# A change to a kernel

A Trainium2 kernel in raw Bass for eight cores. Each change is traced through the code before it is run; then its result is given, and at the end why.

## The inputs

The reference program's inputs, by name, type and shape, before any split over the cores:

~~~text
dense_ctx: float32 [1024, 16]
ids: int32 [1024, 39]
tbl_0: float32 [1000, 32]
tbl_1: float32 [1250, 32]
tbl_2: float32 [1000, 32]
tbl_3: float32 [1250, 32]
tbl_4: float32 [1000, 32]
tbl_5: float32 [1250, 32]
tbl_6: float32 [12500, 32]
tbl_7: float32 [1000, 32]
tbl_8: float32 [12500, 32]
tbl_9: float32 [12500, 32]
tbl_10: float32 [12500, 32]
tbl_11: float32 [125000, 32]
tbl_12: float32 [1250, 32]
tbl_13: float32 [1000, 32]
tbl_14: float32 [12500, 32]
tbl_15: float32 [125000, 32]
tbl_16: float32 [1250, 32]
tbl_17: float32 [1250, 32]
tbl_18: float32 [125000, 32]
tbl_19: float32 [12500, 32]
tbl_20: float32 [125000, 32]
tbl_21: float32 [125000, 32]
tbl_22: float32 [12500, 32]
tbl_23: float32 [12500, 32]
tbl_24: float32 [1250, 32]
tbl_25: float32 [1000, 32]
tbl_26: float32 [125000, 32]
tbl_27: float32 [12500, 32]
tbl_28: float32 [12500, 32]
tbl_29: float32 [12500, 32]
tbl_30: float32 [1000, 32]
tbl_31: float32 [1250, 32]
tbl_32: float32 [1000, 32]
tbl_33: float32 [1000, 32]
tbl_34: float32 [12500, 32]
tbl_35: float32 [1250, 32]
tbl_36: float32 [12500, 32]
tbl_37: float32 [1250, 32]
tbl_38: float32 [12500, 32]
W_top1: float32 [208, 512]
b_top1: float32 [512]
W_top2: float32 [512, 256]
b_top2: float32 [256]
W_top3: float32 [256, 1]
L0_rec_W1: float32 [1521, 128]
L0_rec_W2: float32 [2496, 128]
~~~

## The kernel

This version passes the check below. Lines that stand in the diff are not repeated here, as marked.

~~~python
from contextlib import ExitStack
import numpy as np
import concourse.bass as bass
from concourse import mybir
# ... lines 5 to 10 stand in the diff
B = B_ALL // CORES
K1, K2 = 128, 128
H = K1 // 2
DENSE = 16
TOP1, TOP2 = 512, 256
P = 128
Q = P // D
R = 4
BLOCK = Q * R
NBLK = B // BLOCK
NB = R * P
A = P // BLOCK
GATHERS = -(-F // A)
FPAD = GATHERS * A
PARTS = 3
PF = PARTS * FPAD
GROUPS = 3
GF = GROUPS * F
SHIFTS = [4, 3]
# ... lines 30 to 70 stand in the diff
            return ctx.enter_context(nc.sbuf_tensor(name, shape, dt))
        def pb(name, shape):
            return ctx.enter_context(nc.psum_tensor(name, shape, F32))
        def sem(name):
            return ctx.enter_context(nc.semaphore(name))
        ids_raw = sb("ids_raw", [P, NBLK + 1, GATHERS], mybir.dt.int32)
        idx = sb("idx", [P, NBLK, GATHERS], mybir.dt.int32)
# ... lines 78 to 135 stand in the diff
        parts_ready = sem("parts_ready")
        xt_in_psum = sem("xt_in_psum")
# ... lines 138 to 146 stand in the diff
        h1_turned = sem("h1_turned")
        h1_ready = sem("h1_ready")
# ... lines 149 to 370 stand in the diff
        def _(pe):
# ... lines 372 to 499 stand in the diff
    nc = bacc.Bacc("TRN2", target_bir_lowering=False, num_devices=1)
    per_core = [{} for _ in range(CORES)]
    def give(name, a, split=False):
        whole = None if split else np.ascontiguousarray(a)
        for core, arrays in enumerate(per_core):
            arrays[name] = np.ascontiguousarray(a[core]) if split else whole
        a = per_core[0][name]
        return nc.dram_tensor(name, a.shape, mybir.dt.from_np(a.dtype), kind="ExternalInput").ap()
    tables = [np.asarray(inputs[f"tbl_{f}"]) for f in range(F)]
    fields = np.minimum(np.arange(FPAD), F - 1)
    ids = np.asarray(inputs["ids"])[:, fields].reshape(CORES, NBLK, Q, R, GATHERS, A)
    ids = ids.transpose(0, 2, 3, 5, 1, 4).reshape(CORES, P, NBLK, GATHERS)
    start = np.concatenate([[0], np.cumsum([len(t) for t in tables])]).astype(np.int32)[fields]
    start = np.tile(start.reshape(GATHERS, A).T, (BLOCK, 1))
    ids = np.concatenate([ids, np.broadcast_to(start[None, :, None], (CORES, P, 1, GATHERS))], axis=2)
    w1 = np.asarray(inputs["L0_rec_W1"]).reshape(F, F, K1)
    forward = np.zeros((GF, CHUNKS, H), w1.dtype)
    mirrored = np.zeros((GF, CHUNKS, H), w1.dtype)
    for p in range(RIGHTS):
        for s in range(SHIFTS[p]):
            i, j = pair_fields(p, s)
            forward[:, chunk(s, p)], mirrored[:, chunk(s, p)] = w1[i, j, 0:H], w1[j, i, 0:H]
    forward[(GROUPS - 1) * F:, chunk(0, RIGHTS - 1)] = 0
    mirrored[(GROUPS - 1) * F:, chunk(0, RIGHTS - 1)] = 0
    w2 = np.asarray(inputs["L0_rec_W2"]).reshape(F, H, K2)
    w2_rows = np.zeros((P, I2, K2), w2.dtype)
    for odd in range(2):
        steps = len(range(odd, F, 2))
        w2_rows[odd * H:(odd + 1) * H, :steps] = w2[odd::2].transpose(1, 0, 2)
    kept = np.zeros((2, P, KEPT_STEPS, K1 - H), w1.dtype)
    for at, n, i in kept_places():
        kept[0, at:at + i + 1, n] = w1[i, :i + 1, H:]
        kept[1, at:at + i, n] = w1[:i, i, H:]
    out = nc.dram_tensor("out", (B, 1), F32, kind="ExternalOutput").ap()
    dlrm_tower(
        nc, give("ids", ids, split=True), give("table", np.concatenate(tables)),
        give("one_hot", one_hot()), give("identity", np.eye(P, dtype=np.float32)),
        give("w1_pairs", forward), give("w1_mirrored", mirrored),
        give("w1_kept", kept[0]), give("w1_kept_mirrored", kept[1]), give("w2", w2_rows),
        give("w_top1", np.asarray(inputs["W_top1"])),
        give("b_top1", np.asarray(inputs["b_top1"]).reshape(M1, P).T),
        give("w_top2", np.asarray(inputs["W_top2"]).reshape(M1, P, TOP2).transpose(1, 0, 2)),
        give("b_top2", np.asarray(inputs["b_top2"]).reshape(M2, P).T),
        give("w_top3", np.asarray(inputs["W_top3"]).reshape(M2, P).T),
        give("dense_t", np.asarray(inputs["dense_ctx"]).reshape(CORES, B, DENSE).transpose(0, 2, 1), split=True), out)
    results = run_bass_kernel_spmd(nc, per_core, core_ids=list(range(CORES))).results
    return np.concatenate([results[core]["out"] for core in range(CORES)], axis=0)
~~~

## The check

Each version is built for the chip and then run in the instruction-level simulator with its race detector on. The run must end, and the outputs must be finite and agree with the reference within bounds. A version can fail by a data race, a semaphore race, a deadlock, NaN or inf, wrong values, a read of memory that it has not written, or a refusal by the build. The simulator fills memory that was never written with NaN and refuses most reads of bytes that still belong to an earlier tile.

## Change 1, to the kernel above

~~~diff
--- before.py
+++ after.py
@@ -5,6 +5,7 @@
 from concourse.alu_op_type import AluOpType as ALU
 F32 = mybir.dt.float32
 BF16 = mybir.dt.bfloat16
+U16 = mybir.dt.uint16
 ACT = mybir.ActivationFunctionType
 CORES = 8
 B_ALL, F, D = 1024, 39, 32
@@ -30,41 +31,43 @@
 RIGHTS = len(SHIFTS)
 LEFTS = max(SHIFTS)
 CHUNKS = sum(SHIFTS)
-SHIFT_ROWS = 120
 HALF = NB // 2
 QF = Q * F
 GRAM = H + F
-DIAGS = 3
 RUNS = 2
 RRUN = R // RUNS
 I2 = -(-F // 2)
-LOW = D
-LOW_STEPS = LOW // 4
-HIGH_STEPS = -(-(F - LOW) // 2)
-KEPT_STEPS = LOW_STEPS + HIGH_STEPS
-KEPT_WAIT = 7
+KEPT_STEPS = I2
 M1, M2 = TOP1 // P, TOP2 // P
-EARLY = 2
 PIECES = [(0, GATHERS - 1), (GATHERS - 1, GATHERS)]
+UNITS = [(0, 1), (2, 3), (4, 5), (6,), (7,)]
+LEFT_BANKS = 3
+PROD_SLOTS = 4
+DIAGS = 4
+LEAD = 3
+ONE = 0x3F80
+def unit_of(n):
+    return next(u for u, blocks in enumerate(UNITS) if n in blocks)
 def partners(s):
     return sum(s < n for n in SHIFTS)
 def chunk(s, p):
     return sum(partners(t) for t in range(s)) + p
+def shift_of(c):
+    return next(s for s in range(LEFTS) if c < chunk(s, partners(s)))
 def pair_fields(p, s):
     g, i = np.divmod(np.arange(GF), F)
     return (i + s) % F, (i + CHUNKS * g + sum(SHIFTS[:p + 1]) - 1) % F
 def kept_places():
-    low = [(LOW * (i % 4), i // 4, i) for i in range(LOW)]
-    high = [(H * ((i - LOW) % 2), LOW_STEPS + (i - LOW) // 2, i) for i in range(LOW, F)]
-    return low + high
+    return [(H * (i % 2), i // 2, i) for i in range(F)]
 def one_hot():
-    out = np.zeros((PF, 1 + RIGHTS, P), np.float32)
-    arrays = [np.arange(P) % F] + [pair_fields(p, 0)[1] for p in range(RIGHTS)]
+    out = np.zeros((P, LEFTS + RIGHTS + 1, P), np.uint16)
+    arrays = [pair_fields(0, s)[0] for s in range(LEFTS)] + [pair_fields(p, 0)[1] for p in range(RIGHTS)]
     for n, field in enumerate(arrays):
         for part in range(PARTS):
-            out[part * FPAD + field, n, np.arange(len(field))] = 1.0
+            out[part * FPAD + field, n, np.arange(GF)] = ONE
+    out[np.arange(P), LEFTS + RIGHTS, np.arange(P)] = ONE
     return out
-def dlrm_tower(nc, ids, table, one_hot_sel, identity, w1_pairs, w1_mirrored, w1_kept, w1_kept_mirrored,
+def dlrm_tower(nc, ids, table, one_hot_bits, identity, w1_pairs, w1_mirrored, w1_kept, w1_kept_mirrored,
                w2, w_top1, b_top1, w_top2, b_top2, w_top3, dense_t, out):
     with ExitStack() as ctx:
         def sb(name, shape, dt=F32):
@@ -78,58 +81,64 @@
         rows = sb("rows", [P, NBLK, GATHERS, D])
         xh = sb("xh", [P, NBLK, R, H + PF])
         xt = sb("xt", [PF, 2, NB], BF16)
-        left = sb("left", [P, 2, LEFTS, NB])
-        prod = sb("prod", [GF, 2, CHUNKS, NB])
-        h1t = sb("h1t", [P, 2, HALF])
+        right = sb("right", [P, 2, RIGHTS, NB])
+        prod = sb("prod", [GF, PROD_SLOTS, CHUNKS, NB])
+        h1t = sb("h1t", [P, 2, NB])
         xdiag = sb("xdiag", [P, DIAGS, R, Q, F])
         gh = sb("gh", [P, I2, NBLK, Q, R])
         gx = sb("gx", [P, KEPT_STEPS, NBLK, Q, R])
-        sel = sb("sel", [PF, 1 + RIGHTS, P], BF16)
+        bits = sb("bits", [P, LEFTS + RIGHTS + 1, P], U16)
         ident = sb("ident", [P, P])
-        ident_b = sb("ident_b", [P, P], BF16)
         w1s = sb("w1s", [GF, CHUNKS, H])
+        w1a = sb("w1a", [GF, CHUNKS, H])
+        w1b = sb("w1b", [GF, CHUNKS, H])
         w2s = sb("w2s", [P, I2, K2])
         w1k = sb("w1k", [P, KEPT_STEPS, K1 - H])
         w1k_a = sb("w1k_a", [P, KEPT_STEPS, K1 - H])
         w1k_b = sb("w1k_b", [P, KEPT_STEPS, K1 - H])
-        wt1a = sb("wt1a", [K2, TOP1])
-        wt1b = sb("wt1b", [H + DENSE, TOP1])
+        wt1_2 = sb("wt1_2", [K2, TOP1])
+        wt1_1 = sb("wt1_1", [P, TOP1])
+        wt1_d = sb("wt1_d", [DENSE, TOP1])
         wt2 = sb("wt2", [P, M1, TOP2])
         wt3 = sb("wt3", [P, M2])
         bt1 = sb("bt1", [P, M1])
         bt2 = sb("bt2", [P, M2])
-        z2 = sb("z2", [K2, B])
-        z1 = sb("z1", [H + DENSE, B])
+        dense = sb("dense", [DENSE, B])
+        z = sb("z", [P, 2, B])
         t1 = sb("t1", [P, M1, B])
         t2 = sb("t2", [P, M2, B])
         y = sb("y", [1, B])
-        sel_raw = sb("sel_raw", [PF, 1 + RIGHTS, P])
-        w1a = sb("w1a", [GF, CHUNKS, H])
-        w1b = sb("w1b", [GF, CHUNKS, H])
-        ps_right = pb("ps_right", [P, 2, RIGHTS, NB])
-        ps_main = pb("ps_main", [P, 2, NB])
-        ps_left = pb("ps_left", [P, NB])
+        ps_left = pb("ps_left", [P, LEFT_BANKS, NB])
+        ps_turn = pb("ps_turn", [P, NB])
+        ps_main = pb("ps_main", [P, NB])
+        ps_h1 = pb("ps_h1", [P, NB])
         ps_gram = pb("ps_gram", [P, NB])
-        ps_xt = ps_left[:].bitcast(BF16)[0:PF, 0:NB]
+        ps_z = pb("ps_z", [P, NB])
+        ps_xt = ps_turn[:].bitcast(BF16)[0:PF, 0:NB]
         high = xh[:].bitcast(BF16)[:, :, :, 2 * H + 1::2]
-        banks = ps_right[:].rearrange("p s r n -> p (s r) n")
-        NBANKS = 2 * RIGHTS
-        gram_banks = [ps_left, ps_gram]
-        def gram_of(k):
-            src = gram_banks[k][:, 0:RRUN * QF].rearrange("j (r q i) -> j i q r", r=RRUN, q=Q)
-            return src, slice(k * RRUN, (k + 1) * RRUN)
+        picks = bits[:].bitcast(BF16)
+        ident_b = picks[:, LEFTS + RIGHTS, :]
+        z2_at, z1_at = slice(0, B), slice(B, 2 * B)
+        top1_bank = [ps_left[:, m, 0:B] for m in range(LEFT_BANKS)] + [ps_main[:, 0:B]]
+        top2_bank = [ps_turn[:, 0:B], ps_gram[:, 0:B]]
+        def gram_bank(v):
+            return ps_gram if v % 2 == 0 else ps_h1
+        def gram_of(v):
+            src = gram_bank(v)[:, 0:RRUN * QF].rearrange("j (r q i) -> j i q r", r=RRUN, q=Q)
+            n, k = divmod(v, RUNS)
+            return src, n, slice(k * RRUN, (k + 1) * RRUN)
         ids_in = sem("ids_in")
-        consts_in = sem("consts_in")
+        bits_in = sem("bits_in")
+        w1_in = sem("w1_in")
+        ident_in = sem("ident_in")
         weights_in = sem("weights_in")
         idx_ready = sem("idx_ready")
         gathered = [[sem(f"gathered{n}_{piece}") for piece in range(len(PIECES))] for n in range(NBLK)]
         out_done = sem("out_done")
         diag_zeroed = sem("diag_zeroed")
-        sel_ready = sem("sel_ready")
-        ident_ready = sem("ident_ready")
+        gx_zeroed = sem("gx_zeroed")
         w1_added = sem("w1_added")
         w1_ready = sem("w1_ready")
-        gx_zeroed = sem("gx_zeroed")
         w1k_ready = sem("w1k_ready")
         x_turned = sem("x_turned")
         rest_ready = sem("rest_ready")
@@ -138,9 +147,8 @@
         xt_ready = sem("xt_ready")
         diag_ready = sem("diag_ready")
         left_in_psum = sem("left_in_psum")
-        left_ready = sem("left_ready")
-        shifted = [[sem(f"shifted{n}_{s}") for s in range(LEFTS)] for n in range(2)]
         right_in_psum = sem("right_in_psum")
+        right_ready = sem("right_ready")
         prod_ready = sem("prod_ready")
         prod_used = sem("prod_used")
         h1t_ready = sem("h1t_ready")
@@ -149,222 +157,235 @@
         gram_full = sem("gram_full")
         gh_ready = sem("gh_ready")
         gx_ready = sem("gx_ready")
-        bank_full = sem("bank_full")
-        bank_read = sem("bank_read")
+        z_full = sem("z_full")
+        z2_ready = sem("z2_ready")
+        z1_ready = sem("z1_ready")
+        top_full = sem("top_full")
+        by_act = sem("by_act")
+        by_dve = sem("by_dve")
+        y_ready = sem("y_ready")
         block = ctx.enter_context(nc.Block())
-        order = ([("sum2",), ("kept",)] + [("top1", m) for m in range(M1)] + [("top2", m) for m in range(M2)]
-                 + [("top3", 0)])
-        use = {what: n for n, what in enumerate(order)}
-        bank = {what: banks[:, n % NBANKS] for what, n in use.items()}
-        bank["kept",] = ps_main[:, NBLK % 2]
-        fourth = [slice(n * I2 // 4, (n + 1) * I2 // 4) for n in range(4)]
-        weights = [(w2s[:, fourth[0]], w2[:, fourth[0]]), (bt1[:], b_top1),
-                   (w2s[:, fourth[1]], w2[:, fourth[1]]), (bt2[:], b_top2),
-                   (w2s[:, fourth[2]], w2[:, fourth[2]]), (wt3[:], w_top3),
-                   (w2s[:, fourth[3]], w2[:, fourth[3]]), (z1[H:], dense_t),
-                   (w1k_a[:], w1_kept), (wt1b[0:H], w_top1[0:H]),
-                   (w1k_b[:], w1_kept_mirrored), (wt1b[H:], w_top1[H + K2:]),
-                   (wt1a[:], w_top1[H:H + K2]), (wt2[:], w_top2)]
-        PER_BLOCK = 2
+        weights = [(w2s[:], w2), (w1k_a[:], w1_kept), (w1k_b[:], w1_kept_mirrored),
+                   (wt2[:], w_top2), (wt1_2[:], w_top1[H:H + K2]),
+                   (wt1_1[0:H], w_top1[0:H]), (wt1_1[H:], w_top1[0:H]), (wt1_d[:], w_top1[H + K2:]),
+                   (dense[:], dense_t), (bt1[:], b_top1), (bt2[:], b_top2), (wt3[:], w_top3)]
+        W_ALL = 16 * len(weights)
+        PER_BLOCK = 3
         @block.sync
         def _(sp):
             sp.dma_start(ids_raw[:], ids).then_inc(ids_in, 16)
-            for dst, src in ((ident[:], identity), (sel_raw[:], one_hot_sel), (w1a[:], w1_pairs),
-                             (w1b[:], w1_mirrored)):
-                sp.dma_start(dst, src).then_inc(consts_in, 16)
-            for n in range(NBLK):
-                sp.wait_ge(left_ready, n + 1)
-                if n >= 2:
-                    sp.wait_ge(prod_ready, LEFTS * (n - 1))
-                for s in range(1, LEFTS):
-                    sp.dma_start(left[0:SHIFT_ROWS, n % 2, s], left[s:s + SHIFT_ROWS, n % 2, 0])\
-                      .then_inc(shifted[n % 2][s], 16)
+            sp.dma_start(bits[:], one_hot_bits).then_inc(bits_in, 16)
+            sp.dma_start(w1a[:], w1_pairs).then_inc(w1_in, 16)
+            sp.dma_start(w1b[:], w1_mirrored).then_inc(w1_in, 16)
+            sp.dma_start(ident[:], identity).then_inc(ident_in, 16)
+            for n in range(-(-len(weights) // PER_BLOCK)):
+                sp.wait_ge(prod_ready, LEFTS * (n + 1))
                 for dst, src in weights[PER_BLOCK * n:PER_BLOCK * (n + 1)]:
                     sp.dma_start(dst, src).then_inc(weights_in, 16)
         @block.gpsimd
         def _(pool):
+            def gather(n, g):
+                piece = next(k for k, (first, end) in enumerate(PIECES) if first <= g < end)
+                nc.gpsimd.indirect_dma_start(
+                    rows[:, n, g, :], None, table,
+                    bass.IndirectOffsetOnAxis(ap=idx[:, n, g:g + 1], axis=0)).then_inc(gathered[n][piece], 16)
+            def pace(n, g):
+                p = LEFTS * (n - LEAD)
+                if g == 2:
+                    pool.wait_ge(parts_ready, len(PIECES) * (n - LEAD + 2))
+                else:
+                    pool.wait_ge(prod_ready, p + (g if g > 2 else g + 1))
             pool.wait_ge(idx_ready, 1)
             for n in range(NBLK):
-                for piece, (first, end) in enumerate(PIECES):
-                    for g in range(first, end):
-                        nc.gpsimd.indirect_dma_start(
-                            rows[:, n, g, :], None, table,
-                            bass.IndirectOffsetOnAxis(ap=idx[:, n, g:g + 1], axis=0)).then_inc(gathered[n][piece], 16)
+                for g in range(GATHERS):
+                    if n >= LEAD:
+                        pace(n, g)
+                    gather(n, g)
         @block.vector
         def _(dve):
             dve.wait_ge(ids_in, 16)
             nc.vector.tensor_tensor(idx[:], ids_raw[:, 0:NBLK], ids_raw[:, NBLK:].broadcast_to([P, NBLK, GATHERS]),
                                     ALU.add).then_inc(idx_ready, 1)
+            nc.vector.memset(gx[D:H], 0.0).then_inc(gx_zeroed, 1)
             nc.vector.memset(xdiag[:], 0.0).then_inc(diag_zeroed, 1)
-            nc.vector.memset(gx[D:H, LOW_STEPS:], 0.0).then_inc(gx_zeroed, 1)
-            dve.wait_ge(consts_in, 64)
+            dve.wait_ge(w1_in, 32)
             nc.vector.tensor_tensor(w1s[:], w1a[:], w1b[:], ALU.add).then_inc(w1_added, 1)
             dve.wait_ge(w1_added, 1)
             same = chunk(SHIFTS[0] - 1, 0)
             nc.vector.tensor_copy(w1s[0:F, same, :], w1a[0:F, same, :]).then_inc(w1_ready, 1)
-            def x_part(n, part, piece):
+            def x_part(part, piece):
                 first, end = PIECES[piece]
                 return slice(H + part * FPAD + first * A, H + part * FPAD + end * A)
             def high_half(n, part, piece):
-                at = x_part(n, part, piece)
+                at = x_part(part, piece)
                 return high[:, n, :, at.start - H:at.stop - H]
             def turn(n, piece):
                 first, end = PIECES[piece]
                 dve.wait_ge(gathered[n][piece], 16 * (end - first))
-                nc.vector.transpose(xh[:, n, :, x_part(n, 0, piece)].rearrange("p r (g a) -> p g r a", a=A),
+                nc.vector.transpose(xh[:, n, :, x_part(0, piece)].rearrange("p r (g a) -> p g r a", a=A),
                                     rows[:, n, first:end].rearrange("p g (r a) -> p g r a", a=A)).then_inc(x_turned, 1)
             def split_once(n, piece):
                 dve.wait_ge(x_turned, len(PIECES) * n + piece + 1)
-                nc.vector.tensor_tensor(xh[:, n, :, x_part(n, 1, piece)], xh[:, n, :, x_part(n, 0, piece)],
+                nc.vector.tensor_tensor(xh[:, n, :, x_part(1, piece)], xh[:, n, :, x_part(0, piece)],
                                         high_half(n, 0, piece), ALU.subtract).then_inc(rest_ready, 1)
             def split_twice(n, piece):
                 dve.wait_ge(rest_ready, len(PIECES) * n + piece + 1)
-                nc.vector.tensor_tensor(xh[:, n, :, x_part(n, 2, piece)], xh[:, n, :, x_part(n, 1, piece)],
+                nc.vector.tensor_tensor(xh[:, n, :, x_part(2, piece)], xh[:, n, :, x_part(1, piece)],
                                         high_half(n, 1, piece), ALU.subtract).then_inc(parts_ready, 1)
             def bring(n):
-                pieces = range(len(PIECES))
-                if n == 0:
-                    for piece in pieces:
-                        turn(n, piece)
-                        split_once(n, piece)
-                        split_twice(n, piece)
-                else:
-                    for piece in pieces:
-                        turn(n, piece)
-                    for piece in pieces:
-                        split_once(n, piece)
-                    for piece in pieces:
-                        split_twice(n, piece)
+                for piece in range(len(PIECES)):
+                    turn(n, piece)
+                    split_once(n, piece)
+                    split_twice(n, piece)
             def products(n, s):
+                dve.wait_ge(left_in_psum, LEFTS * n + s + 1)
                 if s == 0:
-                    dve.wait_ge(left_ready, n + 1)
-                    dve.wait_ge(right_in_psum, n + 1)
-                else:
-                    dve.wait_ge(shifted[n % 2][s], 16 * (n // 2 + 1))
-                if n >= 2:
-                    dve.wait_ge(prod_used, LEFTS * (n - 2) + s + 1)
+                    dve.wait_ge(right_ready, RIGHTS * (n + 1))
+                if n >= PROD_SLOTS:
+                    dve.wait_ge(prod_used, LEFTS * unit_of(n - PROD_SLOTS) + s + 1)
                 ps = partners(s)
-                nc.vector.tensor_tensor(prod[:, n % 2, chunk(s, 0):chunk(s, ps), :], ps_right[0:GF, n % 2, 0:ps, :],
-                                        left[0:GF, n % 2, s].unsqueeze(1).broadcast_to([GF, ps, NB]),
-                                        ALU.mult).then_inc(prod_ready, 1)
-            for n in range(-1, NBLK):
-                if 0 <= n:
-                    products(n, 0)
+                left = ps_left[0:GF, (LEFTS * n + s) % LEFT_BANKS]
+                nc.vector.tensor_tensor(prod[:, n % PROD_SLOTS, chunk(s, 0):chunk(s, ps), :],
+                                        left.unsqueeze(1).broadcast_to([GF, ps, NB]),
+                                        right[0:GF, n % 2, 0:ps, :], ALU.mult).then_inc(prod_ready, 1)
+            def move_gx(v):
+                dve.wait_ge(gram_full, v + 1)
+                src, n, r = gram_of(v)
+                for odd in range(2):
+                    steps = len(range(odd, F, 2))
+                    last = nc.vector.tensor_copy(gx[odd * H:odd * H + F, 0:steps, n, :, r], src[H:GRAM, odd::2])
+                last.then_inc(gx_ready, 1)
+            bring(0)
+            for n in range(NBLK):
+                products(n, 0)
+                products(n, 1)
                 if n + 1 < NBLK:
                     bring(n + 1)
-                if 0 <= n:
-                    for s in range(1, LEFTS):
-                        products(n, s)
-            dve.wait_ge(weights_in, 16 * len(weights))
-            nc.vector.tensor_tensor(w1k[:], w1k_a[:], w1k_b[:], ALU.add).then_inc(w1k_ready, 1)
-            for n, k in [(n, k) for n in (NBLK - 2, NBLK - 1) for k in range(RUNS)]:
-                dve.wait_ge(gram_full, RUNS * n + k + 1)
-                dve.wait_ge(gx_ready, RUNS * n + k)
-                src, r = gram_of(k)
-                for a in range(4):
-                    nc.vector.tensor_copy(gx[a * LOW:(a + 1) * LOW, 0:LOW_STEPS, n, :, r], src[H:H + LOW, a:LOW:4])
-                for odd in range(2):
-                    steps = len(range(LOW + odd, F, 2))
-                    last = nc.vector.tensor_copy(gx[odd * H:odd * H + F, LOW_STEPS:LOW_STEPS + steps, n, :, r],
-                                                 src[H:GRAM, LOW + odd::2])
-                last.then_inc(gx_ready, 1)
+                products(n, 2)
+                products(n, 3)
+                if n == NBLK - 2:
+                    dve.wait_ge(weights_in, W_ALL)
+                    nc.vector.tensor_tensor(w1k[:], w1k_a[:], w1k_b[:], ALU.add).then_inc(w1k_ready, 1)
+            move_gx(RUNS * (NBLK - 1))
+            move_gx(RUNS * (NBLK - 1) + 1)
+            dve.wait_ge(z_full, 1)
+            nc.vector.tensor_copy(z[:, 1, :], ps_z[:, z1_at]).then_inc(z1_ready, 1)
+            for full, dst, src, bias in ((2, t1[:, 1], top1_bank[1], bt1[:, 1:2]),
+                                         (4, t1[:, 3], top1_bank[3], bt1[:, 3:4]),
+                                         (6, t2[:, 1], top2_bank[1], bt2[:, 1:2])):
+                dve.wait_ge(top_full, full)
+                nc.vector.tensor_scalar(dst, src, bias, 0.0, op0=ALU.add, op1=ALU.max).then_inc(by_dve, 1)
         @block.scalar
         def _(act):
-            act.wait_ge(consts_in, 64)
-            nc.scalar.copy(ident_b[:], ident[:]).then_inc(ident_ready, 1)
-            nc.scalar.copy(sel[:], sel_raw[:]).then_inc(sel_ready, 1)
             def move_xt(n):
                 act.wait_ge(xt_in_psum, n + 1)
                 if n >= 2:
-                    act.wait_ge(right_in_psum, n - 1)
+                    act.wait_ge(left_in_psum, LEFTS * (n - 1))
                 nc.scalar.copy(xt[:, n % 2], ps_xt).then_inc(xt_ready, 1)
-            def move_left(n):
-                act.wait_ge(left_in_psum, n + 1)
+            def move_right(n, p):
+                act.wait_ge(right_in_psum, RIGHTS * n + p + 1)
                 if n >= 2:
-                    act.wait_ge(prod_ready, LEFTS * (n - 2) + 1)
-                    for s in range(1, LEFTS):
-                        act.wait_ge(shifted[n % 2][s], 16 * (n // 2))
-                nc.scalar.copy(left[:, n % 2, 0], ps_left[:]).then_inc(left_ready, 1)
+                    act.wait_ge(prod_ready, LEFTS * (n - 1))
+                nc.scalar.copy(right[:, n % 2, p], ps_turn[:]).then_inc(right_ready, 1)
+            def move_h1t(u):
+                act.wait_ge(prod_used, LEFTS * (u + 1))
+                if u >= 2:
+                    act.wait_ge(h1_turned, u - 1)
+                cols = slice(0, HALF * len(UNITS[u]))
+                nc.scalar.copy(h1t[:, u % 2, cols], ps_main[:, cols]).then_inc(h1t_ready, 1)
+            def move_h1(u):
+                act.wait_ge(h1_turned, u + 1)
+                first = UNITS[u][0]
+                if len(UNITS[u]) == 2:
+                    dst = xh[:, first:first + 2, :, 0:H]
+                    src = ps_h1[:].rearrange("p (r n k) -> p n r k", r=R, n=2)
+                else:
+                    dst = xh[:, first, :, 0:H].rearrange("p (b r) k -> p r b k", b=2)
+                    src = ps_h1[:, 0:HALF].rearrange("p (r b k) -> p r b k", r=R // 2, b=2)
+                nc.scalar.copy(dst, src).then_inc(h1_ready, 1)
+            def move_gh(v):
+                act.wait_ge(gram_full, v + 1)
+                src, n, r = gram_of(v)
+                for odd in range(2):
+                    steps = len(range(odd, F, 2))
+                    last = nc.scalar.copy(gh[odd * H:(odd + 1) * H, 0:steps, n, :, r], src[0:H, odd::2])
+                last.then_inc(gh_ready, 1)
+            def move_gx(v):
+                if v == 0:
+                    act.wait_ge(gx_zeroed, 1)
+                src, n, r = gram_of(v)
+                for odd in range(2):
+                    steps = len(range(odd, F, 2))
+                    last = nc.scalar.copy(gx[odd * H:odd * H + F, 0:steps, n, :, r], src[H:GRAM, odd::2])
+                last.then_inc(gx_ready, 1)
             def make_diag(n):
+                if n == 0:
+                    act.wait_ge(diag_zeroed, 1)
                 if n >= DIAGS:
                     act.wait_ge(gram_full, RUNS * (n - DIAGS + 1))
-                if n == 0:
-                    act.wait_ge(diag_zeroed, 1)
                 act.wait_ge(x_turned, len(PIECES) * (n + 1))
                 for q in range(Q):
                     at = slice(q * D, (q + 1) * D)
                     done = nc.scalar.copy(xdiag[at, n % DIAGS, :, q, :], xh[at, n, :, H:GRAM])
                 done.then_inc(diag_ready, 1)
-            def move_h1t(n):
-                act.wait_ge(prod_used, LEFTS * (n + 1))
-                if n >= 2:
-                    act.wait_ge(h1_turned, n - 1)
-                nc.scalar.copy(h1t[:, n % 2, :], ps_main[:, n % 2, 0:HALF]).then_inc(h1t_ready, 1)
-            def move_h1(n):
-                act.wait_ge(h1_turned, n + 1)
-                dst = xh[:, n, :, 0:H].rearrange("p (b r) k -> p r b k", b=2)
-                nc.scalar.copy(dst, ps_main[:, n % 2, HALF:NB].rearrange("p (r b k) -> p r b k", r=R // 2, b=2))\
-                  .then_inc(h1_ready, 1)
-            def move_gh(n, k):
-                act.wait_ge(gram_full, RUNS * n + k + 1)
-                src, r = gram_of(k)
-                for odd in range(2):
-                    steps = len(range(odd, F, 2))
-                    last = nc.scalar.copy(gh[odd * H:(odd + 1) * H, 0:steps, n, :, r], src[0:H, odd::2])
-                last.then_inc(gh_ready, 1)
-            def move_gx(n, k):
-                if n == 0 and k == 0:
-                    act.wait_ge(gx_zeroed, 1)
-                act.wait_ge(gram_full, RUNS * n + k + 1)
-                src, r = gram_of(k)
-                for a in range(4):
-                    nc.scalar.copy(gx[a * LOW:(a + 1) * LOW, 0:LOW_STEPS, n, :, r], src[H:H + LOW, a:LOW:4])
-                for odd in range(2):
-                    steps = len(range(LOW + odd, F, 2))
-                    last = nc.scalar.copy(gx[odd * H:odd * H + F, LOW_STEPS:LOW_STEPS + steps, n, :, r],
-                                          src[H:GRAM, LOW + odd::2])
-                last.then_inc(gx_ready, 1)
-            for n in range(-1, NBLK + 1):
-                gram_now = 0 <= n - 1
-                feed = n + 1 < NBLK
-                if gram_now:
-                    move_h1t(n - 1)
-                if feed:
+            def move_gram(n, k):
+                move_gh(RUNS * n + k)
+                move_gx(RUNS * n + k)
+            move_xt(0)
+            move_right(0, 0)
+            move_right(0, 1)
+            make_diag(0)
+            for n in range(NBLK - 2):
+                u = unit_of(n) - 1
+                if n % 2 == 0:
+                    if u >= 0:
+                        move_h1t(u)
                     move_xt(n + 1)
-                if n == NBLK:
-                    move_gh(n - 2, 0)
-                if 0 <= n - 2:
-                    move_gh(n - 2, 1)
-                if 0 <= n - 2 and n < NBLK:
-                    move_gx(n - 2, 1)
-                if feed:
-                    move_left(n + 1)
-                if gram_now:
-                    move_h1(n - 1)
-                if feed:
+                    if u >= 0:
+                        move_h1(u)
+                    move_right(n + 1, 0)
+                    if u >= 0:
+                        move_gram(n - 2, 0)
+                    move_right(n + 1, 1)
                     make_diag(n + 1)
-                if gram_now and n != NBLK - 1:
-                    move_gh(n - 1, 0)
-                if gram_now and n < NBLK - 1:
-                    move_gx(n - 1, 0)
-            move_gh(NBLK - 1, 1)
-            act.wait_ge(bank_full, use["sum2",] + 1)
-            nc.scalar.copy(z2[:], bank["sum2",][:, 0:B]).then_inc(bank_read, 1)
-            act.wait_ge(bank_full, use["kept",] + 1)
-            for half in range(2):
-                last = nc.scalar.copy(z1[0:K1 - H, half * B // 2:(half + 1) * B // 2],
-                                      bank["kept",][half * H:(half + 1) * H, 0:B // 2])
-            last.then_inc(bank_read, 1)
-            act.wait_ge(weights_in, 16 * len(weights))
-            for stage, count, dst, bias in (("top1", M1, t1, bt1), ("top2", M2, t2, bt2)):
-                for m in range(count):
-                    act.wait_ge(bank_full, use[stage, m] + 1)
-                    nc.scalar.activation(dst[:, m, :], bank[stage, m][:, 0:B], ACT.Relu,
-                                         bias=bias[:, m:m + 1]).then_inc(bank_read, 1)
-            last = use["top3", 0]
-            act.wait_ge(bank_full, last + 1)
-            nc.scalar.copy(y[:], bank["top3", 0][0:1, 0:B]).then_inc(bank_read, 1)
-            act.wait_ge(bank_read, last + 1)
+                    if u >= 0:
+                        move_gram(n - 2, 1)
+                else:
+                    if n >= 3:
+                        move_gram(n - 2, 0)
+                        move_gram(n - 2, 1)
+                    move_xt(n + 1)
+                    move_right(n + 1, 0)
+                    move_right(n + 1, 1)
+                    make_diag(n + 1)
+            move_h1t(2)
+            move_h1(2)
+            move_gram(4, 0)
+            move_gram(4, 1)
+            move_gram(5, 0)
+            move_gram(5, 1)
+            move_xt(7)
+            move_right(7, 0)
+            move_right(7, 1)
+            make_diag(7)
+            move_h1t(3)
+            move_h1(3)
+            move_gram(6, 0)
+            move_gram(6, 1)
+            move_h1t(4)
+            move_h1(4)
+            move_gh(14)
+            move_gh(15)
+            act.wait_ge(z_full, 1)
+            nc.scalar.copy(z[:, 0, :], ps_z[:, z2_at]).then_inc(z2_ready, 1)
+            for full, dst, src, bias in ((1, t1[:, 0], top1_bank[0], bt1[:, 0:1]),
+                                         (3, t1[:, 2], top1_bank[2], bt1[:, 2:3]),
+                                         (5, t2[:, 0], top2_bank[0], bt2[:, 0:1])):
+                act.wait_ge(top_full, full)
+                nc.scalar.activation(dst, src, ACT.Relu, bias=bias).then_inc(by_act, 1)
+            act.wait_ge(top_full, 7)
+            nc.scalar.copy(y[:], ps_h1[0:1, 0:B]).then_inc(y_ready, 1)
+            act.wait_ge(y_ready, 1)
             act.dma_start(out.rearrange("b o -> o b"), y[:]).then_inc(out_done, 16)
             act.wait_ge(out_done, 16)
         @block.tensor
@@ -372,128 +393,186 @@
             def turn_x(n):
                 pe.wait_ge(parts_ready, len(PIECES) * (n + 1))
                 if n >= 1:
-                    pe.wait_ge(left_ready, n)
-                if n >= 3:
-                    pe.wait_ge(gh_ready, RUNS * (n - 3) + 1)
-                    pe.wait_ge(gx_ready, RUNS * (n - 3) + 1)
+                    pe.wait_ge(right_ready, RIGHTS * n)
                 for r in range(R):
-                    last = nc.tensor.transpose(ps_xt[:, r * P:(r + 1) * P], high[:, n, r], ident_b[:])
+                    last = nc.tensor.transpose(ps_xt[:, r * P:(r + 1) * P], high[:, n, r], ident_b)
                 last.then_inc(xt_in_psum, 1)
-            def spread(n):
+            def spread_right(n, p):
                 pe.wait_ge(xt_ready, n + 1)
-                nc.tensor.matmul(ps_left[:], sel[:, 0, :], xt[:, n % 2, :], start=True, stop=True)\
-                  .then_inc(left_in_psum, 1)
-                if n >= 2:
-                    pe.wait_ge(prod_ready, LEFTS * (n - 1))
-                for p in range(RIGHTS):
-                    last = nc.tensor.matmul(ps_right[:, n % 2, p, :], sel[:, 1 + p, :], xt[:, n % 2, :],
+                if p >= 1:
+                    pe.wait_ge(right_ready, RIGHTS * n + p)
+                nc.tensor.matmul(ps_turn[:], picks[0:PF, LEFTS + p, :], xt[:, n % 2, :], start=True, stop=True)\
+                  .then_inc(right_in_psum, 1)
+            def spread_left(n, s):
+                pe.wait_ge(xt_ready, n + 1)
+                at = LEFTS * n + s
+                if at >= LEFT_BANKS:
+                    pe.wait_ge(prod_ready, at - LEFT_BANKS + 1)
+                nc.tensor.matmul(ps_left[:, at % LEFT_BANKS], picks[0:PF, s, :], xt[:, n % 2, :],
+                                 start=True, stop=True).then_inc(left_in_psum, 1)
+            def contract(u, chunks):
+                blocks = UNITS[u]
+                for c in chunks:
+                    s = shift_of(c)
+                    if c == 0 and u == 0:
+                        pe.wait_ge(w1_ready, 1)
+                    if c == 0 and u >= 1:
+                        pe.wait_ge(h1t_ready, u)
+                    pe.wait_ge(prod_ready, LEFTS * blocks[-1] + s + 1)
+                    for half in range(2):
+                        if len(blocks) == 2:
+                            cols, x = slice(0, NB), prod[:, blocks[half] % PROD_SLOTS, c, :]
+                        else:
+                            cols = slice(0, HALF)
+                            x = prod[:, blocks[0] % PROD_SLOTS, c, half * HALF:(half + 1) * HALF]
+                        last = nc.tensor.matmul(ps_main[half * H:(half + 1) * H, cols], w1s[:, c, :], x,
+                                                start=(c == 0), stop=(c == CHUNKS - 1))
+                    if c == chunk(s, partners(s)) - 1:
+                        last.then_inc(prod_used, 1)
+            def turn_h1(u):
+                if u == 0:
+                    pe.wait_ge(ident_in, 16)
+                pe.wait_ge(h1t_ready, u + 1)
+                if u >= 1:
+                    pe.wait_ge(gh_ready, RUNS * (UNITS[u - 1][-1] + 1))
+                    pe.wait_ge(gx_ready, RUNS * (UNITS[u - 1][-1] + 1))
+                for r in range(R * len(UNITS[u]) // 2):
+                    at = slice(r * P, (r + 1) * P)
+                    last = nc.tensor.transpose(ps_h1[:, at], h1t[:, u % 2, at], ident[:])
+                last.then_inc(h1_turned, 1)
+            def grams(n, k):
+                v = RUNS * n + k
+                pe.wait_ge(h1_ready, unit_of(n) + 1)
+                pe.wait_ge(diag_ready, n + 1)
+                if v >= 2:
+                    pe.wait_ge(gh_ready, v - 1)
+                    pe.wait_ge(gx_ready, v - 1)
+                for i in range(RRUN):
+                    r = k * RRUN + i
+                    last = nc.tensor.matmul(gram_bank(v)[0:GRAM, i * QF:(i + 1) * QF], xh[:, n, r, 0:GRAM],
+                                            xdiag[:, n % DIAGS, r].rearrange("p q i -> p (q i)"),
                                             start=True, stop=True)
-                last.then_inc(right_in_psum, 1)
-            def contract(n, s):
-                if n == 0 and s == 0:
-                    pe.wait_ge(w1_ready, 1)
-                if n >= 2 and s == 0:
-                    pe.wait_ge(h1_ready, n - 1)
-                pe.wait_ge(prod_ready, LEFTS * n + s + 1)
-                for c in range(chunk(s, 0), chunk(s, partners(s))):
-                    for half in range(2):
-                        last = nc.tensor.matmul(ps_main[half * H:(half + 1) * H, n % 2, 0:HALF], w1s[:, c, :],
-                                                prod[:, n % 2, c, half * HALF:(half + 1) * HALF],
-                                                start=(c == 0), stop=(c == CHUNKS - 1))
-                last.then_inc(prod_used, 1)
-            def turn_h1(n):
-                pe.wait_ge(h1t_ready, n + 1)
-                for r in range(R // 2):
-                    at = slice(r * P, (r + 1) * P)
-                    last = nc.tensor.transpose(ps_main[:, n % 2, HALF:NB][:, at], h1t[:, n % 2, at], ident[:])
-                last.then_inc(h1_turned, 1)
-            def grams(n):
-                pe.wait_ge(h1_ready, n + 1)
-                pe.wait_ge(diag_ready, n + 1)
-                pe.wait_ge(left_ready, min(n + 3, NBLK))
-                for k in range(RUNS):
-                    if n >= 1:
-                        pe.wait_ge(gh_ready, RUNS * (n - 1) + k + 1)
-                        pe.wait_ge(gx_ready, RUNS * (n - 1) + k + 1)
-                    for i in range(RRUN):
-                        r = k * RRUN + i
-                        last = nc.tensor.matmul(gram_banks[k][0:GRAM, i * QF:(i + 1) * QF], xh[:, n, r, 0:GRAM],
-                                                xdiag[:, n % DIAGS, r].rearrange("p q i -> p (q i)"),
-                                                start=True, stop=True)
-                    last.then_inc(gram_full, 1)
-            def sum2():
-                pe.wait_ge(prod_ready, LEFTS * NBLK)
-                pe.wait_ge(weights_in, 16 * len(weights))
-                pe.wait_ge(gh_ready, RUNS * NBLK)
-                for n in range(I2):
+                last.then_inc(gram_full, 1)
+            def sum2(steps, first, end):
+                if steps.start == 0:
+                    pe.wait_ge(weights_in, W_ALL)
+                    pe.wait_ge(gh_ready, RUNS * end)
+                for n in steps:
                     of = slice(0, P if 2 * n + 1 < F else H)
-                    last = nc.tensor.matmul(bank["sum2",][:, 0:B], w2s[of, n, :],
-                                            gh[of, n].rearrange("k j q r -> k (j q r)"),
+                    last = nc.tensor.matmul(ps_z[:, first * BLOCK:end * BLOCK], w2s[of, n, :],
+                                            gh[of, n, first:end].rearrange("k j q r -> k (j q r)"),
                                             start=(n == 0), stop=(n == I2 - 1))
-                last.then_inc(bank_full, 1)
-            def kept(half, steps):
-                if half == 0:
-                    pe.wait_ge(weights_in, 16 * len(weights))
+                return last
+            def kept(steps):
+                if steps.start == 0:
                     pe.wait_ge(w1k_ready, 1)
-                    pe.wait_ge(h1_ready, NBLK - 1)
-                pe.wait_ge(gx_ready, RUNS * (half + 1) * NBLK // 2)
+                    pe.wait_ge(gx_ready, RUNS * NBLK)
                 for n in steps:
-                    of = slice(0, P if n < LOW_STEPS else F if n == KEPT_STEPS - 1 else H + F)
-                    last = nc.tensor.matmul(bank["kept",][half * H:(half + 1) * H, 0:B // 2], w1k[of, n, :],
-                                            gx[of, n, half * NBLK // 2:(half + 1) * NBLK // 2]
-                                            .rearrange("k j q r -> k (j q r)"),
-                                            start=(n == 0), stop=(n == KEPT_STEPS - 1))
-                if half == 1:
-                    last.then_inc(bank_full, 1)
-            def top(stage, outputs, operands):
-                for k, (x, weight, made_by) in enumerate(operands):
-                    pe.wait_ge(bank_read, use[made_by] + 1)
-                    for m in outputs:
-                        c = use[stage, m]
-                        if k == 0 and c - NBANKS >= 0:
-                            pe.wait_ge(bank_read, c - NBANKS + 1)
-                        w = weight(m)
-                        last = nc.tensor.matmul(bank[stage, m][0:w.shape[-1], 0:B], w, x[:],
-                                                start=(k == 0), stop=(k == len(operands) - 1))
-                        if k == len(operands) - 1:
-                            last.then_inc(bank_full, 1)
-            pe.wait_ge(ident_ready, 1)
-            pe.wait_ge(sel_ready, 1)
-            for n in range(-1, NBLK + 1):
-                main = 0 <= n < NBLK
-                feed = n + 1 < NBLK
-                gram_now = 0 <= n - 1
-                if main and n + 1 <= EARLY:
-                    contract(n, 0)
-                if feed:
-                    turn_x(n + 1)
-                if gram_now and n + 1 <= EARLY:
-                    turn_h1(n - 1)
-                if main and n + 1 > EARLY:
-                    contract(n, 0)
-                if feed:
-                    spread(n + 1)
-                if gram_now and n + 1 > EARLY:
-                    turn_h1(n - 1)
-                if n == NBLK:
-                    kept(0, range(KEPT_WAIT))
-                if main:
-                    contract(n, 1)
-                if gram_now and n != NBLK - 1:
-                    grams(n - 1)
-                if main:
-                    for s in range(2, LEFTS):
-                        contract(n, s)
-                if n == NBLK - 1:
-                    grams(n - 1)
-            kept(0, range(KEPT_WAIT, KEPT_STEPS))
-            sum2()
-            kept(1, range(KEPT_STEPS))
-            top("top1", range(M1), [(z2, lambda m: wt1a[:, m * P:(m + 1) * P], ("sum2",)),
-                                    (z1, lambda m: wt1b[:, m * P:(m + 1) * P], ("kept",))])
-            top("top2", range(M2), [(t1[:, k], lambda m, k=k: wt2[:, k, m * P:(m + 1) * P], ("top1", k))
-                                    for k in range(M1)])
-            top("top3", range(1), [(t2[:, k], lambda m, k=k: wt3[:, k:k + 1], ("top2", k)) for k in range(M2)])
+                    of = slice(0, F if n == KEPT_STEPS - 1 else H + F)
+                    half = slice(n % 2 * H, (n % 2 + 1) * H)
+                    nc.tensor.matmul(ps_z[half, z1_at], w1k[of, n, :], gx[of, n].rearrange("k j q r -> k (j q r)"),
+                                     start=(n < 2), stop=(n >= KEPT_STEPS - 2))
+            def columns(m):
+                return slice(m * P, (m + 1) * P)
+            pe.wait_ge(bits_in, 16)
+            turn_x(0)
+            spread_right(0, 0)
+            spread_left(0, 0)
+            spread_right(0, 1)
+            spread_left(0, 1)
+            spread_left(0, 2)
+            for n in range(NBLK - 2):
+                f = n + 1
+                u = unit_of(n)
+                if n % 2 == 0:
+                    if n >= 2:
+                        contract(u - 1, range(4, 5))
+                    spread_left(n, 3)
+                    if n >= 2:
+                        contract(u - 1, range(5, CHUNKS))
+                    turn_x(f)
+                    if n >= 2:
+                        turn_h1(u - 1)
+                    spread_right(f, 0)
+                    if n >= 2:
+                        grams(n - 2, 0)
+                    spread_left(f, 0)
+                    spread_right(f, 1)
+                    spread_left(f, 1)
+                    if n >= 2:
+                        grams(n - 2, 1)
+                    spread_left(f, 2)
+                else:
+                    if n >= 3:
+                        grams(n - 2, 0)
+                    spread_left(n, 3)
+                    contract(u, range(0, 2))
+                    if n >= 3:
+                        grams(n - 2, 1)
+                    contract(u, range(2, 3))
+                    turn_x(f)
+                    contract(u, range(3, 4))
+                    spread_right(f, 0)
+                    spread_left(f, 0)
+                    spread_right(f, 1)
+                    spread_left(f, 1)
+                    spread_left(f, 2)
+            contract(2, range(4, 5))
+            spread_left(6, 3)
+            contract(2, range(5, CHUNKS))
+            turn_h1(2)
+            grams(4, 0)
+            grams(4, 1)
+            contract(3, range(0, 2))
+            grams(5, 0)
+            grams(5, 1)
+            contract(3, range(2, 4))
+            turn_x(7)
+            sum2(range(0, 4), 0, 6)
+            spread_right(7, 0)
+            spread_left(7, 0)
+            contract(3, range(4, 6))
+            spread_right(7, 1)
+            spread_left(7, 1)
+            contract(3, range(6, CHUNKS))
+            spread_left(7, 2)
+            sum2(range(4, 8), 0, 6)
+            spread_left(7, 3)
+            turn_h1(3)
+            contract(4, range(0, 2))
+            grams(6, 0)
+            contract(4, range(2, 4))
+            grams(6, 1)
+            contract(4, range(4, 6))
+            sum2(range(8, 12), 0, 6)
+            contract(4, range(6, CHUNKS))
+            sum2(range(12, 14), 0, 6)
+            turn_h1(4)
+            sum2(range(14, 16), 0, 6)
+            grams(7, 0)
+            grams(7, 1)
+            sum2(range(16, I2), 0, 6)
+            for m in range(M1):
+                nc.tensor.matmul(top1_bank[m], wt1_d[:, columns(m)], dense[:], start=True, stop=False)
+            kept(range(0, KEPT_STEPS))
+            sum2(range(0, I2), 6, 8).then_inc(z_full, 1)
+            pe.wait_ge(z1_ready, 1)
+            pe.wait_ge(z2_ready, 1)
+            for m in range(M1):
+                nc.tensor.matmul(top1_bank[m], wt1_1[:, columns(m)], z[:, 1, :], start=False, stop=False)
+                nc.tensor.matmul(top1_bank[m], wt1_2[:, columns(m)], z[:, 0, :], start=False, stop=True)\
+                  .then_inc(top_full, 1)
+            for k in range(M1):
+                pe.wait_ge(by_act if k % 2 == 0 else by_dve, k // 2 + 1)
+                for m in range(M2):
+                    last = nc.tensor.matmul(top2_bank[m], wt2[:, k, columns(m)], t1[:, k], start=(k == 0),
+                                            stop=(k == M1 - 1))
+                    if k == M1 - 1:
+                        last.then_inc(top_full, 1)
+            for k in range(M2):
+                pe.wait_ge(by_act if k == 0 else by_dve, 3)
+                last = nc.tensor.matmul(ps_h1[0:1, 0:B], wt3[:, k:k + 1], t2[:, k], start=(k == 0), stop=(k == M2 - 1))
+            last.then_inc(top_full, 1)
 def kernel(**inputs):
     from concourse import bacc
     from concourse.bass_utils import run_bass_kernel_spmd
~~~

### Trace

1. The hunks, in order.
 - Constants: `UNITS`, `LEFT_BANKS = 3`, `PROD_SLOTS = 4`, `DIAGS = 4`, `LEAD = 3`; `kept_places` is reshaped to 20 steps; the one-hot table becomes uint16 bits.
 - Buffers: `left` goes, `right` arrives, `prod` has 4 slots, and `bits`, `wt1_1`, `wt1_d`, `dense` and `z` are new. PSUM is `ps_left` (3 banks), `ps_turn`, `ps_main`, `ps_h1`, `ps_gram` and `ps_z`.
 - Semaphores: `right_ready`, `z_full`, `z1_ready`, `z2_ready`, `top_full`, `by_act`, `by_dve` and others.
 - Queues: SP loads weights by pace, Pool paces its gathers, DVE multiplies from `ps_left` and takes half the tail, ACT moves the rest, and PE has a hand-written order.

2. Space and values. PSUM is 3+5 = 8 banks. SBUF comes to about 180 KB per partition, led by `prod` at 57,344 and `xh` at 23,552, well below 208 KiB. `ONE = 0x3F80` is bf16 1.0, and `picks` bitcasts `bits` after `bits_in` 16. Left arrays depend only on s and right arrays only on p, as `pair_fields` gives. `shift_of` maps c 0,1→0, 2,3→1, 4,5→2, 6→3.

3. Is a `ps_left` bank overwritten early? For at = 4n+s the bank is at%3, and `spread_left` waits `prod_ready >= at-2`. At 3 needs 1, at 14 needs 12, at 31 needs 29. That is product at-3, the last reader of the bank.

4. `ps_turn`: `turn_x(n)` waits `right_ready` 2n, `spread_right(n,0)` waits `xt_ready` n+1, and p=1 waits `right_ready` 2n+1. The xt slot is reused after `left_in_psum` 4(n-1), which follows both right spreads of n-2 on PE. The right slot is reused after `prod_ready` 4(n-1). Each reuse has its wait.

5. Product slots. Block 4, s=0 waits `prod_used` 1; blocks 6 and 7 wait 4+s+1. `contract` increments on c = 1, 3, 5, 6, so each unit adds 4, including the splits (4,5) and (5,7). Closed. In a pair unit each half writes its own partitions 0:64 or 64:128 for 512 columns. The transposed columns are (r, n, k), as `move_h1` unpacks them; singles unpack (r, b, k) with r = 2b+r'.

6. Does the hand order deadlock? First trip: PE issues `spread_left(0,3)` (prod 1) before `turn_x(1)`, which needs `bring(1)` after products(0,1). Middle, n=4: `contract(1,4)` needs 15, `spread_left(4,3)` needs 17, and product (4,0) needs `right_ready` 10 and `prod_used` 1, all earlier work. `turn_h1(1)` needs `h1t_ready` 2 and gh, gx 4; ACT moved block 1 in n=3. Last: `spread_left(7,3)` needs 29; DVE reaches product (7,0) after `weights_in` 192, and SP's four batches need only `prod_ready` 4, 8, 12, 16. Pool's last paces are `prod_ready` 20 and `parts_ready` 12. `turn_h1(4)` needs gh, gx 14, which ACT supplies before `move_h1t(4)`. No cycle is found.

7. `ps_h1` carries transposes and odd grams. `grams` waits `h1_ready` unit+1 and gh, gx v-1. Can DVE's increment of `gx_ready` for v=14 stand in for ACT's v=13 in grams(7,1)? `turn_h1(4)` comes before grams(7,0) and has already waited `gx_ready` 14, when only ACT could have incremented. Closed by that wait.

8. gx and kept. `memset(gx[D:H], 0.0)` fills rows 32:64, and later copies cover 0:39 and 64:103. Step 19 reads only 0:39. w1k rows match (H*(i%2), i//2). Even steps accumulate in partitions 0:64 and odd ones in 64:128, summed by the doubled `wt1_1`.

9. `ps_z` accumulation. sum2(0,6) ends with step 19 before `kept` starts, and `kept` ends before sum2(6,8). The Trainium skill's PSUM page says that a first matmul clears a whole bank's bits on its quadrants, not the data, so finished sums survive. The two kept groups use different quadrants. All columns 0:256 are written.

10. Cross-engine reads of one bank. v=14 and 15: ACT reads `src[0:H]`, quadrants 0 and 1, while DVE reads `src[H:GRAM]`, quadrants 2 and 3. They do not meet.

11. Now `ps_z`: DVE has `dve.wait_ge(z_full, 1)` then `tensor_copy(z[:, 1, :], ps_z[:, z1_at])`. ACT has `act.wait_ge(z_full, 1)` then `copy(z[:, 0, :], ps_z[:, z2_at])`. Both cover partitions 0:128 of the same 2 KiB bank, columns 128:256 and 0:128. Does anything order them? `z1_ready` and `z2_ready` are waited on only by PE, and `move_gh(15)` and `move_gx(15)` come before `z_full`, since sum2(6,8) waits `gh_ready` 16 and `kept` waits `gx_ready` 16. Both engines are normally parked on the same increment, so the reads begin together. The PSUM page states that two engines on one bank and quadrant collide, ScalarE-read with VectorE-read included, also at disjoint columns. This stays open.

12. Top layers. Each `top1_bank` is a separate bank; the dense matmuls follow `contract(4)` (prod 32) and `turn_h1(4)` (`h1t_ready` 5). `top_full` 1 to 4 match m 0 to 3, with 5, 6, 7 after them; `by_act` and `by_dve` each reach 3. `ps_turn`, `ps_gram` and `ps_h1` are free through `z1_ready` and `z2_ready`. Biases are covered through PE's or DVE's wait on `W_ALL`. The DVE `tensor_scalar` reads one PSUM tensor and an fp32 pointer scalar, which is legal.

13. Weighing. Slots, counts, shapes and the engine order hold. The one fault found is the unordered pair of reads of `ps_z` by ACT and DVE, released by one increment on all four quadrants. It breaks the bank rule, though the bytes differ and neither access writes. The remaining doubt is whether the detector counts two reads. The forecast is a bank conflict at the z copies, and correct values if read pairs are let through.

Verdict before the run: it fails with a data race (chance of passing: 48 in 100).

### Result

The version failed with a data race.

~~~text
PsumBankConflict: PSUM bank conflict (core 0): Activation READ(ps_z) and the earlier DVE READ(ps_z) both use PSUM bank 7, partitions 0-31, and nothing orders them: the earlier instruction is DVE instruction #91 and engine Activation is only synchronized with DVE instructions through #90.
Prior Instruction I-424 : DVE TensorCopy wait:S[z_full]>=1 out=[dt.float32@z_set+128:[[256, 128], [1, 128]]] in=[dt.float32@ps_z_set+128:[[512, 128], [1, 128]]]  update:S[z1_ready]++1
Current Instruction I-645 : ACT TensorCopy wait:S[z_full]>=1 out=[dt.float32@z_set:[[256, 128], [1, 128]]] in=[dt.float32@ps_z_set:[[512, 128], [1, 128]]]  update:S[z2_ready]++1
~~~

## Trying a fix

Step 11 found this fault. DVE's I-424 reads `ps_z` from column 128 and ACT's I-645 from column 0, both in bank 7 after `z_full` 1; ACT is synchronized only through DVE #90, not #91. ACT must wait for `z1_ready`, which I-424 already raises.

~~~diff
--- before.py
+++ after.py
@@ -378,4 +378,5 @@
             move_gh(15)
             act.wait_ge(z_full, 1)
+            act.wait_ge(z1_ready, 1)
             nc.scalar.copy(z[:, 0, :], ps_z[:, z2_at]).then_inc(z2_ready, 1)
             for full, dst, src, bias in ((1, t1[:, 0], top1_bank[0], bt1[:, 0:1]),
~~~

The new wait puts ACT's read of `ps_z` after the completion of DVE's read. DVE needs only `z_full` for that copy, so no cycle arises, and `z1_ready` still rises once, with PE's wait unchanged. Later reads use separate banks: `top1_bank`, `top2_bank` and `ps_h1`, each after its `top_full` count. What remains is a wrong value or a race in the tail, which the first run never reached; the counts recomputed there hold. Chance of passing: 91 in 100.

The patched version passed the check.

The passing run confirms that ordering ACT's `ps_z` copy behind DVE's removes the fault, with values and the rest of the tail in bounds; it was not run on a chip. The patch cures it and gives up the overlap of the two copies. "ACT must wait for `z1_ready`" is too strong: DVE waiting for `z2_ready` before its own copy, or the kept sum in another bank, would also separate the reads.

## Why change 1 failed

The deciding rule is in the Trainium skill's PSUM page: two engines may not use one bank and quadrant together, reads included, even at disjoint columns. Before the change the two sums lay in separate banks, `bank["sum2",]` and `bank["kept",]`, and ACT alone drained both in its own queue. A chip is at risk too: the page reports status 1004 and wrong data for colliding reads.

The trace in hindsight. The forecast before the first run was right. Step 11 decided it: besides the shared bank and quadrants, it showed that the earlier gram moves are ordered before `z_full`, which left this one pair.

Recounted, and holding: `prod` 57,344 bytes, waits 15 and 17 at n = 4, 29 for `spread_left(7,3)`, Pool's last paces 20 and 12, and `weights_in` 192.

Step 13 left open "whether the detector counts two reads"; the first result settles that it does. The order of increments in step 7 and the quadrant split in step 10 stand unchanged in the patched version, whose whole run drew no report. Step 7 closes by the code, step 10 by the page.

To carry over. When a change packs two results into one PSUM bank and drains them on ACT and DVE after the same semaphore, check bank and quadrant rather than columns, and treat two reads of one bank and quadrant by different engines as a conflict unless a wait orders them.
